# A change to a kernel

A Trainium2 kernel in raw Bass. Each change is traced through the code before it is run; then its result is given, and at the end why.

## The inputs

From the reference program:

~~~python
kernel_name = 'mk_xattn_seq_d1_seqx_r2_13e2b8'
_drawn_inputs = setup_inputs
def setup_inputs(seed: int=0):
    np.random.seed(seed)
    _w = jnp.asarray
    def _rec_inputs():
        import jax
        import jax.numpy as jnp
        _rk = jax.random.key(seed)
        x = -0.0002928 + 1 * jax.random.normal(jax.random.fold_in(_rk, 1), (8, 1024, 512), jnp.float32)
        _lenS = 1024 - jax.random.randint(jax.random.fold_in(_rk, 7), (8,), 0, max(1, 1024 // 4) + 1, jnp.int32)
        _lenS2 = 64 - jax.random.randint(jax.random.fold_in(_rk, 8), (8,), 0, max(1, 64 // 4) + 1, jnp.int32)
        _ctx_1024P = jax.random.normal(jax.random.fold_in(_rk, 11), (8, 16, 512), jnp.float32)
        _ctx_1024c = jax.random.dirichlet(jax.random.fold_in(_rk, 511), 0.3 * jnp.ones((16,), jnp.float32), (8, 64))
        _ctx_1024t = jnp.einsum('bsk,bkd->bsd', _ctx_1024c, _ctx_1024P)
        _ctx_1024t = _ctx_1024t * jax.lax.rsqrt(jnp.mean(jnp.square(_ctx_1024t)) + 1e-12) * 0.953939
        ctx_1024 = -1.39393e-06 + 0.999914 * (_ctx_1024t + 0.3 * jax.random.normal(jax.random.fold_in(_rk, 611), (8, 64, 512), jnp.float32))
        return (x, ctx_1024)
    x, ctx_1024 = _rec_inputs()
    def _L0_xattn_setup():
        import jax, jax.numpy as jnp
        import numpy as np
        D_MODEL = 512
        NUM_HEADS = 16
        D_K = D_MODEL // NUM_HEADS
        LN_EPS = 1e-05
        key = jax.random.key(seed)
        ks = jax.random.split(key, 9)
        B, S = (2, 1024)
        scale = 1.0 / np.sqrt(D_MODEL)
        return {'query': jax.random.normal(ks[0], (B, S, D_MODEL), jnp.float32), 'key': jax.random.normal(ks[1], (B, S, D_MODEL), jnp.float32), 'value': jax.random.normal(ks[2], (B, S, D_MODEL), jnp.float32), 'w_q': jax.random.normal(ks[3], (D_MODEL, D_MODEL), jnp.float32) * scale, 'w_k': jax.random.normal(ks[4], (D_MODEL, D_MODEL), jnp.float32) * scale, 'w_v': jax.random.normal(ks[5], (D_MODEL, D_MODEL), jnp.float32) * scale, 'w_o': jax.random.normal(ks[6], (D_MODEL, D_MODEL), jnp.float32) * scale, 'b_o': jnp.zeros((D_MODEL,), jnp.float32), 'ln_gamma': jnp.ones((D_MODEL,), jnp.float32), 'ln_beta': jnp.zeros((D_MODEL,), jnp.float32)}
    _L0_xattn_all = _L0_xattn_setup()
    _L0_xattn_in = {k: v for k, v in _L0_xattn_all.items() if k in ('w_q', 'w_k', 'w_v', 'w_o', 'b_o', 'ln_gamma', 'ln_beta')}
    del _L0_xattn_all
    return {'x': x, 'ctx_1024': ctx_1024, 'L0_xattn_w_q': _L0_xattn_in['w_q'], 'L0_xattn_w_k': _L0_xattn_in['w_k'], 'L0_xattn_w_v': _L0_xattn_in['w_v'], 'L0_xattn_w_o': _L0_xattn_in['w_o'], 'L0_xattn_b_o': _L0_xattn_in['b_o'], 'L0_xattn_ln_gamma': _L0_xattn_in['ln_gamma'], 'L0_xattn_ln_beta': _L0_xattn_in['ln_beta']}
def setup_inputs(seed=0):
    import zlib
    import numpy as np
    out = dict(_drawn_inputs(seed))
    spreads = {'L0_xattn_b_o': (0.0, 0.1),
     'L0_xattn_ln_gamma': (1.0, 0.2),
     'L0_xattn_ln_beta': (0.0, 0.1)}
    factors = {}
    for name, (base, spread) in spreads.items():
        noise = np.random.default_rng([zlib.crc32(name.encode()), seed]).standard_normal(out[name].shape)
        drawn = base * np.exp(spread * noise) if base else spread * noise
        out[name] = jnp.asarray(drawn.astype(out[name].dtype))
    for name, factor in factors.items():
        out[name] = (out[name] * factor).astype(out[name].dtype)
    return out
~~~

## The kernel

This version passes the check below. Parts that the changes do not touch are left out, as marked.

~~~python
from contextlib import ExitStack
import concourse.bass as bass
from concourse import mybir
def cross_attention_kernel(nc, xT, x, ctxT, wqT, wkT, wvT, woT, b_o, gamma, beta, out):
    fp32, fp32r = mybir.dt.float32, mybir.dt.float32r
    ALU, ACT, AX = mybir.AluOpType, mybir.ActivationFunctionType, mybir.AxisListType
    P = 128
    DM, ROWS = xT.shape
    CTX_ROWS = ctxT.shape[1]
    BATCHES, HEADS = 8, 16
    KEYS = CTX_ROWS // BATCHES
    DK = DM // HEADS
    KT = DM // P
    CHUNK = 512
    CHUNKS = ROWS // CHUNK
    G = KT
    SLOTS = CHUNKS * G
    TILES = ROWS // P
    PER_BATCH = SLOTS // BATCHES
    OUT_LAG = 7
    SPLIT_AHEAD = 5
    BY_VECTOR = (57, 58, 61, 63)
    WARM = 10
    SCALE = float(DK) ** -0.5
    EPS = 1e-5
    assert CHUNKS == 2 * BATCHES and 2 * KEYS == P and KT * P == DM and TILES == SLOTS and DK == 32
    def wait(eng, sem, value):
        if value > 0:
            eng.wait_ge(sem, value)
# ... lines 30 to 32 left out
    with ExitStack() as ctx:
        def sb(name, shape, dt, stack=ctx):
            return stack.enter_context(nc.sbuf_tensor(name, shape, dt))
        def sem(name):
            return ctx.enter_context(nc.semaphore(name))
        def tiled(names, dt, stack=ctx):
            return [sb(name, [P, KT, DM], dt, stack) for name in names]
# ... lines 40 to 43 left out
            wv_lo, wv_hi = tiled(("wv_lo", "wv_hi"), fp32r, first)
        z, y = (sb(n, [P, 4, DM], fp32) for n in ("z", "y"))
        wq_hi, wo_hi = tiled(("wq_hi", "wo_hi"), fp32r)
        keys_hi, keys_lo = (sb(n, [P, BATCHES, G, KEYS], fp32r) for n in ("keys_hi", "keys_lo"))
        values = sb("values", [P, BATCHES, G, 2, DK], fp32)
        ones = sb("ones", [P, DK], fp32)
        kbd_hi, kbd_lo = sb("kbd_hi", [P, 2, G, P], fp32r), sb("kbd_lo", [P, 2, G, P], fp32r)
        gamma_row, beta_row, bias_row = (sb(n, [P, DM], fp32) for n in ("gamma_row", "beta_row", "bias_row"))
        signs = sb("signs", [P, 2, KEYS], fp32)
        select = sb("select", [P, P], fp32r)
        xT_raw = sb("xT_raw", [P, KT, CHUNK], fp32)
        x_hi, x_lo = sb("x_hi", [P, 2, KT, CHUNK], fp32r), sb("x_lo", [P, 2, KT, CHUNK], fp32r)
        q_hi, q_lo = sb("q_hi", [P, 2, CHUNK], fp32r), sb("q_lo", [P, 2, CHUNK], fp32r)
        turned = sb("turned", [P, 2 * CHUNK], fp32)
        max_rows = sb("max_rows", [P, 2, CHUNK], fp32r)
        probs = sb("probs", [P, 2, 2, CHUNK], fp32)
# ... lines 60 to 75 left out
        def ps(name, banks):
            return ctx.enter_context(nc.psum_tensor(name, [P, banks, 512], fp32))
        ps_s, ps_q, ps_o = ps("ps_s", 6), ps("ps_q", 1), ps("ps_o", 1)
        def scores(n):
            return ps_s[:, 2 * (n % 3):2 * (n % 3) + 2, :]
        def context_and_sums(n):
            return scores(n)
# ... lines 83 to 86 left out
        def by_scalar(i):
            return i - sum(d < i for d in BY_VECTOR)
# ... lines 89 to 94 left out
        y_stored = [sem(f"y_stored{s}") for s in range(4)]
        keys_zeroed, consts_done, ones_done = sem("keys_zeroed"), sem("consts_done"), sem("ones_done")
        select_filled = sem("select_filled")
        first_keys_hi_done, first_keys_lo_done = sem("first_keys_hi_done"), sem("first_keys_lo_done")
        keys_product, keys_hi_done, keys_lo_done = sem("keys_product"), sem("keys_hi_done"), sem("keys_lo_done")
        values_product, even_values_done, odd_values_done = (
            sem("values_product"), sem("even_values_done"), sem("odd_values_done"))
        kbd_filled = [sem(f"kbd_filled{s}") for s in range(2)]
        ctx_hi_done, wk_hi_done, wq_hi_done, wv_hi_done, wo_hi_done = (
            sem(f"{n}_hi_done") for n in ("ctx", "wk", "wq", "wv", "wo"))
        ctx_lo_done, wk_lo_done, wq_lo_done, wv_lo_done, wo_lo_done = (
            sem(f"{n}_lo_done") for n in ("ctx", "wk", "wq", "wv", "wo"))
        x_hi_done, x_lo_done = sem("x_hi_done"), sem("x_lo_done")
        q_product, q_hi_done, q_lo_done = sem("q_product"), sem("q_hi_done"), sem("q_lo_done")
        scores_done, turned_done, half_max_done = sem("scores_done"), sem("turned_done"), sem("half_max_done")
        upper_max_done, row_max_done, max_hi_done = sem("upper_max_done"), sem("row_max_done"), sem("max_hi_done")
        max_lo_done, max_turned_done = sem("max_lo_done"), sem("max_turned_done")
# ... lines 112 to 114 left out
        c_product, log_sum_done, inverse_done, c_raw_done = (
            sem(n) for n in ("c_product", "log_sum_done", "inverse_done", "c_raw_done"))
# ... lines 117 to 122 left out
        mean_negated_done = sem("mean_negated_done")
        def key_blocks(t, s, j):
            return t[DK * j:DK * (j + 1), s, :, KEYS * (j % 2):KEYS * (j % 2 + 1)]
        def fill_keys(queue, b, part, j):
            t, bd = ((keys_hi, kbd_hi), (keys_lo, kbd_lo))[part]
            queue.dma_start(key_blocks(bd, b % 2, j).bitcast(fp32), t[DK * j:DK * (j + 1), b, :, :].bitcast(fp32)
                            ).then_inc(kbd_filled[b % 2], 16)
        def projected_values(parity, head):
            return ps_o[KEYS * parity:KEYS * (parity + 1), 0, :].rearrange(
                "k (g p h d) -> k g p h d", g=G, p=2, h=2)[:, :, :, head, :]
        block = ctx.enter_context(nc.Block())
        @block.sync
        def _(sp):
            def load(raw, k, src, loaded):
                sp.dma_start(raw[:, k, :], src[k, :, :]).then_inc(loaded[k], 16)
# ... lines 138 to 159 left out
            def load_x(i):
                wait(sp, z_done, i - 7)
                sp.dma_start(x_raw[:, i % 8, :], x[P * i:P * (i + 1), :]).then_inc(x_loaded[i % 8], 16)
            def fill_max_rows(n):
                sp.wait_ge(max_turned_done, n + 1)
                wait(sp, shifted_done, n - 1)
                for row in (0, 64):
                    sp.dma_start(max_rows[row:row + 8, n % 2, :].bitcast(fp32).rearrange("p (b j) -> p b j", j=32),
                                 max_turned[:, n % 2, :]).then_inc(max_rows_filled[n % 2], 16)
            def load_ahead(t):
                u = t + SPLIT_AHEAD + 3
                if u < SLOTS:
                    sp.wait_ge(x_lo_done, u - KT + 1)
                    load_xT(u)
            def next_keys(t):
                b, r = t // PER_BATCH + 1, t % PER_BATCH
                if b < BATCHES and r < 4:
                    if r == 0:
                        wait(sp, scores_done, t)
                    for f in (2 * r, 2 * r + 1):
                        fill_keys(sp, b, f // 4, f % 4)
            def store(i):
                if i in BY_VECTOR:
                    sp.wait_ge(last_y_done, BY_VECTOR.index(i) + 1)
                else:
                    sp.wait_ge(y_done, by_scalar(i) + 1)
                sp.dma_start(out[P * i:P * (i + 1), :], y[:, i % 4, :]).then_inc(y_stored[i % 4], 16)
            for quadrant, head in enumerate((0, 2, 1, 3)):
                sp.dma_start(wo_raw[DK * quadrant:DK * (quadrant + 1), :, :],
                             woT.rearrange("(k h d) n -> h d k n", k=KT, h=4)[head, :, :, :]).then_inc(wo_loaded, 16)
            sp.dma_start(bias_row[:, :], b_o.partition_broadcast(P)).then_inc(bias_loaded, 16)
            for row, src in ((gamma_row, gamma), (beta_row, beta)):
                sp.dma_start(row[:, :], src.partition_broadcast(P)).then_inc(gains_loaded, 16)
            for i in range(4):
                load_x(i)
            sp.wait_ge(keys_zeroed, 4)
            sp.wait_ge(keys_lo_done, G)
            for t in range(OUT_LAG):
                fill_max_rows(t)
                load_ahead(t)
# ... lines 200 to 208 left out
                fill_max_rows(t - 1)
                next_keys(t)
            fill_max_rows(SLOTS - 1)
            for i in (55, 56, 57, 58, 59, 60, 61, 63, 62):
                store(i)
            for s in range(4):
                sp.wait_ge(y_stored[s], 16 * TILES // 4)
        @block.tensor
        def _(pe):
            def three_passes(dst, pairs, first=True, last=True):
                passes = [p for (l_hi, l_lo), (r_hi, r_lo) in pairs
                          for p in ((l_lo, r_hi), (l_hi, r_lo), (l_hi, r_hi))]
# ... lines 221 to 223 left out
                return mm
            pe.wait_ge(keys_zeroed, 1)
            for _ in range(WARM):
                nc.tensor.matmul(ps_s[:, 5, :], kbd_hi[:, 0, 0, :], kbd_hi[:, 0, :, :], start=True, stop=True)
            for k in range(KT):
                pe.wait_ge(ctx_lo_done, k + 1)
                pe.wait_ge(wk_lo_done, k + 1)
                for g in range(G):
# ... lines 232 to 234 left out
                                      first=(k == 0), last=(k == KT - 1))
                    if k == KT - 1:
                        mm.then_inc(keys_product, 1)
            def project_queries(n):
                c, g = divmod(n, G)
                wait(pe, q_lo_done, n)
                if g == 0 and c > 0:
                    pe.wait_ge(x_lo_done, KT * (c + 1))
                for k in range(KT):
                    if n == 0:
                        pe.wait_ge(x_lo_done, k + 1)
                        pe.wait_ge(wq_lo_done, k + 1)
                    mm = three_passes(ps_q[:, 0, :], [
                        ((wq_hi[:, k, g * P:(g + 1) * P], wq_lo[:, k, g * P:(g + 1) * P]),
                         (x_hi[:, c % 2, k, :], x_lo[:, c % 2, k, :]))], first=(k == 0), last=(k == KT - 1))
                mm.then_inc(q_product, 1)
            def project_values(b2, ks):
# ... lines 252 to 260 left out
                                      first=(k == 0), last=(k == KT - 1))
                if ks[-1] == KT - 1:
                    mm.then_inc(values_product, 1)
            def score(n, steps=range(3)):
                b, g, s = n // PER_BATCH, n % G, n % 2
                if steps[0] == 0:
                    wait(pe, q_lo_done, n + 1)
                    if n == 0:
                        pe.wait_ge(first_keys_hi_done, 4)
                        pe.wait_ge(first_keys_lo_done, 4)
                    elif n % PER_BATCH == 0:
                        pe.wait_ge(kbd_filled[b % 2], 16 * 8 * ((b + 1) // 2))
                    wait(pe, c_raw_done, n - 2)
                passes = ((kbd_lo, q_hi), (kbd_hi, q_lo), (kbd_hi, q_hi))
                for step in steps:
                    lhs, rhs = passes[step]
                    for pair in range(2):
                        rows = slice(64 * pair, 64 * (pair + 1))
                        mm = nc.tensor.matmul(scores(n)[:, pair, :], lhs[rows, b % 2, g, :], rhs[rows, s, :],
                                              start=(step == 0), stop=(step == 2))
                if steps[-1] == 2:
                    mm.then_inc(scores_done, 1)
            def subtract_max(n):
                if n == 0:
                    pe.wait_ge(select_filled, 16 * 8)
                pe.wait_ge(max_rows_filled[n % 2], 32 * (n // 2 + 1))
                for pair in range(2):
                    rows = slice(64 * pair, 64 * (pair + 1))
                    mm = nc.tensor.matmul(scores(n)[:, pair, :], select[rows, :], max_rows[rows, n % 2, :],
                                          start=False, stop=True, skip_group_check=True)
                mm.then_inc(shifted_done, 1)
            def combine_values(n):
                b, g = n // PER_BATCH, n % G
                pe.wait_ge(exp_done, n + 1)
                if n == 0:
                    pe.wait_ge(ones_done, 1)
                if n % PER_BATCH == 0:
                    pe.wait_ge(odd_values_done if b % 2 else even_values_done, 2 * (b // 2 + 1))
                for what in range(2):
                    for pair in range(2):
                        for head in range(2):
                            rows, col = slice(64 * head, 64 * (head + 1)), 64 * (what ^ head) + 32 * pair
                            mm = nc.tensor.matmul(context_and_sums(n)[col:col + DK, what, :],
                                                  ones[rows, :] if what else values[rows, b, g, pair, :],
                                                  probs[rows, n % 2, pair, :], start=True, stop=True)
                mm.then_inc(c_product, 1)
            def project_output(i, ks=range(KT)):
                c, t = divmod(i, G)
                rows = slice(t * P, (t + 1) * P)
                if ks[0] == 0:
                    if i == TILES - OUT_LAG:
                        pe.wait_ge(q_lo_done, SLOTS)
                    elif i >= TILES - 2:
                        pe.wait_ge(c_raw_done, 62)
                    elif i < TILES - OUT_LAG:
                        pe.wait_ge(z_done, i)
# ... lines 317 to 328 left out
            def project_both(n, i, second):
                qc, g = divmod(n, G)
                oc, t = divmod(i, G)
                lower, upper = slice(0, 64), slice(64, 128)
                dims, tile = slice(g * P, (g + 1) * P), slice(t * P, (t + 1) * P)
                w, x_ = (wq_hi, wq_lo), (x_hi, x_lo)
                cx, wo = (c_hi[oc % 2], c_lo[oc % 2]), (wo_hi, wo_lo)
                def query(half, k, step):
                    l, r = ((1, 0), (0, 1), (0, 0))[step]
                    return nc.tensor.matmul(ps_q[:, 0, :], w[l][half, k, dims], x_[r][half, qc % 2, k, :],
                                            start=(half is lower and k == 0 and step == 0),
                                            stop=(half is upper and k == KT - 1 and step == 2))
                def output(half, k, step):
                    l, r = ((1, 0), (0, 1), (0, 0))[step]
                    return nc.tensor.matmul(ps_o[:, 0, :], cx[l][half, k, tile], wo[r][half, k, :],
                                            start=(half is upper and k == 0 and step == 0),
                                            stop=(half is lower and k == KT - 1 and step == 2))
                if not second:
                    if i == 0:
                        pe.wait_ge(wo_lo_done, KT)
                        pe.wait_ge(even_values_done, 2 * KT)
                        pe.wait_ge(odd_values_done, 2 * KT)
                    wait(pe, z_done, i)
                    wait(pe, q_lo_done, n)
                    for k in range(KT):
                        if t == 0:
                            pe.wait_ge(c_lo_done, G * oc + k + 1)
                        if g == 0:
                            pe.wait_ge(x_lo_done, KT * qc + k + 1)
                        for step in range(3):
                            query(lower, k, step)
                            mm = output(upper, k, step)
                    mm.then_inc(first_halves_done, 1)
                else:
                    pe.wait_ge(first_halves_done, i + 1)
                    for k in range(KT):
                        for step in range(3):
                            mm_q, mm_o = query(upper, k, step), output(lower, k, step)
                            if k == KT - 1 and step == 2:
                                mm_q.then_inc(q_product, 1)
                                mm_o.then_inc(o_product, 1)
# ... lines 370 to 386 left out
            for t in range(OUT_LAG, SLOTS - 1):
                project_both(t + 1, t - OUT_LAG, False)
                subtract_max(t - 2)
                score(t, range(1))
                project_both(t + 1, t - OUT_LAG, True)
                score(t, range(1, 3))
                combine_values(t - 2)
            subtract_max(61)
            project_output(56, range(KT))
# ... lines 396 to 413 left out
        def _(act):
            nc.scalar.preload_act_table_set("natural_log_exp_and_others")
            def to_hi(dst, src):
                return nc.scalar.activation(dst, src, ACT.Copy)
            def split_hi(hi, raw, k, loaded, done):
                act.wait_ge(loaded[k], 16)
                to_hi(hi[:, k, :], raw[:, k, :]).then_inc(done, 1)
            def split_x(u):
                c, k = divmod(u, KT)
                act.wait_ge(xT_loaded[k], 16 * (c + 1))
                if k == 0:
                    wait(act, q_product, KT * (c - 1))
                to_hi(x_hi[:, c % 2, k, :], xT_raw[:, k, :]).then_inc(x_hi_done, 1)
            def even_values(b2):
                act.wait_ge(values_product, b2 + 1)
                for head in range(2):
                    to_hi(values[64 * head:64 * (head + 1), 2 * b2, :, :, :], projected_values(0, head)
                          ).then_inc(even_values_done, 1)
            def queries_to_hi(n):
                wait(act, scores_done, n - 1)
                act.wait_ge(q_product, n + 1)
                to_hi(q_hi[:, n % 2, :], ps_q[:, 0, :]).then_inc(q_hi_done, 1)
            def negate_max(n):
                act.wait_ge(row_max_done, n + 1)
                wait(act, max_turned_done, n)
                nc.scalar.activation(max_hl[:, 1, :], max_hl[:, 0, :].bitcast(fp32), ACT.Identity, scale=-1.0
                                     ).then_inc(max_hi_done, 1)
            def log_sums(n):
                act.wait_ge(c_product, n + 1)
                wait(act, c_raw_done, n)
                nc.scalar.activation(inverse[0:64, :], context_and_sums(n)[64:128, 1, :], ACT.Ln)
                nc.scalar.activation(inverse[64:128, :], context_and_sums(n)[0:64, 1, :], ACT.Ln).then_inc(log_sum_done, 1)
            def invert_sums(n):
                act.wait_ge(log_sum_done, n + 1)
                nc.scalar.activation(inverse[:, :], inverse[:, :], ACT.Exp, scale=-1.0).then_inc(inverse_done, 1)
            def context_to_hi(n):
                c, g = divmod(n, G)
                if n == 0:
                    act.wait_ge(keys_product, G)
                if n == G:
                    act.wait_ge(values_product, KT)
                if g == 0:
                    wait(act, o_product, G * (c - 1))
                act.wait_ge(c_raw_done, n + 1)
                to_hi(c_hi[c % 2][:, g, :], c_raw[:, :]).then_inc(c_hi_done, 1)
            def invert_deviation(i):
                s = i % 8
                act.wait_ge(mean_var_done, i + 1)
                wait(act, normed_done, i - 7)
                nc.scalar.activation(log_var[:, s:s + 1], mean_var[:, s, 1:2], ACT.Ln, bias=eps_column[:, :]
                                     ).then_inc(log_var_done, 1)
                act.wait_ge(log_var_done, i + 1)
                nc.scalar.activation(rstd[:, s:s + 1], log_var[:, s:s + 1], ACT.Exp, scale=-0.5
                                     ).then_inc(rstd_done, 1)
            def normalise(i):
                s, c = i % 4, i % 8
                act.wait_ge(shift_done, by_scalar(i) + 1)
                wait(act, y_stored[s], 16 * (i // 4))
                nc.scalar.activation(y[:, s, :], z[:, s, :], ACT.Identity, bias=shift[:, c:c + 1],
                                     scale=rstd[:, c:c + 1]).then_inc(normed_done, 1)
            def shift_mean(i):
                c = i % 8
                nc.scalar.activation(shift[:, c:c + 1], mean_var[:, c, 0:1], ACT.Identity, scale=-1.0
                                     ).then_inc(mean_negated_done, 1)
                act.wait_ge(mean_negated_done, by_scalar(i) - by_scalar(59) + 1)
                act.wait_ge(rstd_done, i + 1)
                nc.scalar.activation(shift[:, c:c + 1], shift[:, c:c + 1], ACT.Identity, scale=rstd[:, c:c + 1]
                                     ).then_inc(shift_done, 1)
            def exponentiate(n):
                act.wait_ge(shifted_done, n + 1)
                wait(act, c_product, n - 1)
                nc.scalar.activation(probs[:, n % 2, :, :], scores(n), ACT.Exp,
                                     scale=SCALE).then_inc(exp_done, 1)
# ... lines 487 to 490 left out
                split_hi(wq_hi, wq_raw, k, wq_loaded, wq_hi_done)
            for u in range(KT):
                split_x(u)
            for g in range(G):
                act.wait_ge(keys_product, g + 1)
                to_hi(keys_hi[:, :, g, :], ps_s[:, g, :].rearrange("p (b k) -> p b k", k=KEYS)).then_inc(keys_hi_done, 1)
            act.wait_ge(keys_zeroed, 4)
            act.wait_ge(keys_hi_done, G)
            for j in range(4):
                to_hi(key_blocks(kbd_hi, 0, j), keys_hi[DK * j:DK * (j + 1), 0, :, :].bitcast(fp32)
                      ).then_inc(first_keys_hi_done, 1)
            queries_to_hi(0)
            for u in range(KT, SPLIT_AHEAD):
                split_x(u)
            for t in range(OUT_LAG):
# ... lines 506 to 511 left out
                    exponentiate(t - 2)
                if t >= 3:
                    context_to_hi(t - 3)
                    queries_to_hi(t + 1)
                split_x(t + SPLIT_AHEAD)
                if 2 <= t < 2 + KT:
                    if t == 2:
                        act.wait_ge(wo_loaded, 16 * 4)
                    to_hi(wo_hi[:, t - 2, :], wo_raw[:, t - 2, :]).then_inc(wo_hi_done, 1)
                if t < 3:
                    queries_to_hi(t + 1)
                    negate_max(t)
                if t % 2 == 0:
                    even_values(t // 2)
            for t in range(OUT_LAG, SLOTS - 1):
                i = t - OUT_LAG - 1
                if i >= 1:
                    normalise(i - 1)
                log_sums(t - 3)
                invert_sums(t - 3)
                if t + SPLIT_AHEAD < SLOTS:
                    split_x(t + SPLIT_AHEAD)
                negate_max(t - 1)
                exponentiate(t - 2)
                context_to_hi(t - 3)
                if i >= 0:
                    invert_deviation(i)
                queries_to_hi(t + 1)
            normalise(54)
            log_sums(60)
            invert_sums(60)
            exponentiate(61)
            context_to_hi(60)
            invert_deviation(55)
            negate_max(62)
# ... lines 547 to 573 left out
        def _(dve):
            def to_lo(dst, whole, hi):
                return nc.vector.tensor_tensor(dst, whole, hi.bitcast(fp32), ALU.subtract)
            def split_lo(raw, hi, lo, k, hi_done, lo_done):
                dve.wait_ge(hi_done, k + 1)
                to_lo(lo[:, k, :], raw[:, k, :], hi[:, k, :]).then_inc(lo_done, 1)
            def odd_values(b2):
                dve.wait_ge(values_product, b2 + 1)
                for head in range(2):
                    nc.vector.tensor_copy(values[64 * head:64 * (head + 1), 2 * b2 + 1, :, :, :],
                                          projected_values(1, head)).then_inc(odd_values_done, 1)
            def queries_to_lo(n):
                dve.wait_ge(q_hi_done, n + 1)
                to_lo(q_lo[:, n % 2, :], ps_q[:, 0, :], q_hi[:, n % 2, :]).then_inc(q_lo_done, 1)
            for t in (kbd_hi, kbd_lo):
                for half in range(2):
                    nc.vector.memset(t[:, half, :, :].bitcast(fp32), 0.0).then_inc(keys_zeroed, 1)
            for k in range(KT):
                split_lo(ctx_raw, ctx_hi, ctx_lo, k, ctx_hi_done, ctx_lo_done)
                split_lo(wk_raw, wk_hi, wk_lo, k, wk_hi_done, wk_lo_done)
            for k in range(KT):
                split_lo(wq_raw, wq_hi, wq_lo, k, wq_hi_done, wq_lo_done)
            for k in range(KT):
                dve.wait_ge(x_hi_done, k + 1)
                to_lo(x_lo[:, 0, k, :], xT_raw[:, k, :], x_hi[:, 0, k, :]).then_inc(x_lo_done, 1)
            for g in range(G):
                dve.wait_ge(keys_hi_done, g + 1)
                to_lo(keys_lo[:, :, g, :], ps_s[:, g, :].rearrange("p (b k) -> p b k", k=KEYS), keys_hi[:, :, g, :]
                      ).then_inc(keys_lo_done, 1)
            for j in range(4):
                dims = slice(DK * j, DK * (j + 1))
                to_lo(key_blocks(kbd_lo, 0, j), ps_s[dims, 0:G, 0:KEYS], keys_hi[dims, 0, :, :]
                      ).then_inc(first_keys_lo_done, 1)
            queries_to_lo(0)
            def turn_scores(n):
                dve.wait_ge(scores_done, n + 1)
                nc.vector.transpose(turned[:, :], scores(n).rearrange("p b r -> p (b r)")
                                    ).then_inc(turned_done, 1)
            def half_maxima(n):
                dve.wait_ge(turned_done, n + 1)
                nc.vector.tensor_reduce(half_max[:, 0, :], turned[:, :].rearrange("p (b i) -> p b i", i=32),
                                        axis=AX.X, op=ALU.max).then_inc(half_max_done, 1)
            def fold_halves(n):
                dve.wait_ge(half_max_done, n + 1)
                if n == 0:
                    dve.wait_ge(consts_done, 1)
                for first in (0, 64):
                    nc.vector.tensor_reduce(half_max[first:first + 32, 1, :],
                                            half_max[first + 32:first + 64, 0, :].unsqueeze(2),
                                            axis=AX.X, op=ALU.max).then_inc(upper_max_done, 1)
                dve.wait_ge(upper_max_done, 2 * (n + 1))
                wait(dve, max_hi_done, n)
                nc.vector.tensor_reduce(max_hl[:, 0, :].bitcast(fp32), half_max[:, :, :].rearrange("p h b -> p b h"),
                                        axis=AX.X, op=ALU.max).then_inc(row_max_done, 1)
            def turn_max(n):
                dve.wait_ge(max_hi_done, n + 1)
                for first in (0, 64):
                    nc.vector.tensor_reduce(max_hl[first + 32:first + 64, 1, :].bitcast(fp32),
                                            max_hl[first:first + 32, :, :].bitcast(fp32).rearrange("p h b -> p b h"),
                                            axis=AX.X, op=ALU.add).then_inc(max_lo_done, 1)
                dve.wait_ge(max_lo_done, 2 * (n + 1))
                if n >= 2:
                    dve.wait_ge(max_rows_filled[n % 2], 32 * (n // 2))
                nc.vector.transpose(max_turned[:, n % 2, :], max_hl[:, 1, :].bitcast(fp32)).then_inc(max_turned_done, 1)
            def divide(n):
                dve.wait_ge(inverse_done, n + 1)
                wait(dve, c_lo_done, n)
                nc.vector.tensor_tensor(c_raw[:, :], context_and_sums(n)[:, 0, :], inverse[:, :], ALU.mult).then_inc(c_raw_done, 1)
            def add_residual(i):
                dve.wait_ge(o_product, i + 1)
                dve.wait_ge(x_biased, i + 1)
                if i - 4 in BY_VECTOR:
                    dve.wait_ge(last_scaled_done, BY_VECTOR.index(i - 4) + 1)
                elif i >= 4:
                    dve.wait_ge(normed_done, by_scalar(i - 4) + 1)
                nc.vector.tensor_tensor(z[:, i % 4, :], out_bank(i), x_raw[:, i % 8, :], ALU.add).then_inc(z_done, 1)
            def statistics(i):
                dve.wait_ge(z_done, i + 1)
                nc.vector.bn_stats(stats[:, i % 8, :], z[:, i % 4, :]).then_inc(stats_done, 1)
                dve.wait_ge(stats_done, i + 1)
                wait(dve, shift_done, i - 7)
                nc.vector.bn_aggr(mean_var[:, i % 8, :], stats[:, i % 8, :]).then_inc(mean_var_done, 1)
# ... lines 656 to 672 left out
            for t in range(OUT_LAG):
                if t >= 4:
                    turn_max(t - 1)
                if t >= 3:
                    divide(t - 3)
                    queries_to_lo(t + 1)
                turn_scores(t)
                if t == OUT_LAG - 1:
                    odd_values(t // 2)
                half_maxima(t)
                fold_halves(t)
                if t < 3:
                    queries_to_lo(t + 1)
                    turn_max(t)
                if t % 2 == 0 and t < OUT_LAG - 1:
                    odd_values(t // 2)
            for t in range(OUT_LAG, SLOTS - 2):
                i = t - OUT_LAG
                if i >= 1:
                    turn_scores(t - 1)
                    half_maxima(t - 1)
                divide(t - 3)
                if i >= 1:
                    fold_halves(t - 1)
                    statistics(i - 1)
                turn_max(t - 1)
                add_residual(i)
                queries_to_lo(t + 1)
            turn_scores(61)
            half_maxima(61)
            divide(59)
            fold_halves(61)
            turn_max(61)
            statistics(54)
            add_residual(55)
            queries_to_lo(63)
            statistics(55)
            turn_scores(62)
            divide(60)
# ... lines 712 to 747 left out
        def _(pool):
# ... lines 749 to 761 left out
            def split_x(u):
                c, k = divmod(u, KT)
                pool.wait_ge(x_hi_done, u + 1)
                if u == KT:
                    pool.wait_ge(x_lo_done, KT)
                nc.gpsimd.tensor_tensor(x_lo[:, c % 2, k, :], xT_raw[:, k, :],
                                        x_hi[:, c % 2, k, :].bitcast(fp32), ALU.subtract).then_inc(x_lo_done, 1)
            def context_to_lo(n):
                c, g = divmod(n, G)
                pool.wait_ge(c_hi_done, n + 1)
                nc.gpsimd.tensor_tensor(c_lo[c % 2][:, g, :], c_raw[:, :], c_hi[c % 2][:, g, :].bitcast(fp32),
                                        ALU.subtract).then_inc(c_lo_done, 1)
            def add_bias(i):
                if i == 0:
                    pool.wait_ge(bias_loaded, 16)
                pool.wait_ge(x_loaded[i % 8], 16 * (i // 8 + 1))
                nc.gpsimd.tensor_tensor(x_raw[:, i % 8, :], x_raw[:, i % 8, :], bias_row[:, :], ALU.add
                                        ).then_inc(x_biased, 1)
            def shift_mean(i):
                s = i % 8
                pool.wait_ge(rstd_done, i + 1)
                wait(pool, normed_done, i - 7)
                nc.gpsimd.tensor_scalar(shift[:, s:s + 1], mean_var[:, s, 0:1], rstd[:, s:s + 1], -1.0,
                                        ALU.mult, ALU.mult).then_inc(shift_done, 1)
            def scale(i):
                s = i % 4
                if i == 0:
                    pool.wait_ge(gains_loaded, 32)
                pool.wait_ge(normed_done, by_scalar(i) + 1)
                nc.gpsimd.tensor_tensor(y[:, s, :], y[:, s, :], gamma_row[:, :], ALU.mult).then_inc(scaled_done, 1)
                pool.wait_ge(scaled_done, by_scalar(i) + 1)
                nc.gpsimd.tensor_tensor(y[:, s, :], y[:, s, :], beta_row[:, :], ALU.add).then_inc(y_done, 1)
# ... lines 794 to 807 left out
            for t in range(OUT_LAG, SLOTS - 1):
                i = t - OUT_LAG - 1
                if i >= 1:
                    scale(i - 1)
                if t + SPLIT_AHEAD < SLOTS:
                    split_x(t + SPLIT_AHEAD)
                add_bias(t - 1)
                context_to_lo(t - 3)
                if i >= 0:
                    shift_mean(i)
            scale(54)
# ... lines 819 to 829 left out
def kernel(x, ctx_1024, L0_xattn_w_q, L0_xattn_w_k, L0_xattn_w_v, L0_xattn_w_o, L0_xattn_b_o,
# ... lines 831 to 835 left out
    rows = x.reshape(-1, x.shape[-1])
# ... lines 837 to 844 left out
    args = [nc.dram_tensor(name, a.shape, mybir.dt.from_np(a.dtype), kind="ExternalInput").ap()
            for name, a in arrays.items()]
    out = nc.dram_tensor("out", rows.shape, mybir.dt.from_np(rows.dtype), kind="ExternalOutput").ap()
# ... lines 848 to 851 left out
~~~

## The check

Each version is built for the chip and then run in the instruction-level simulator with its race detector on. The run must end, and the outputs must be finite and agree with the reference within bounds. A version can fail by a data race, a semaphore race, a deadlock, NaN or inf, wrong values, a read of memory that it has not written, or a refusal by the build. The simulator fills memory that was never written with NaN and refuses most reads of bytes that still belong to an earlier tile.

## Change 1, to the kernel above

~~~diff
--- before.py
+++ after.py
@@ -20,7 +20,7 @@
     OUT_LAG = 7
     SPLIT_AHEAD = 5
     BY_VECTOR = (57, 58, 61, 63)
-    WARM = 10
+    WARM = 5
     SCALE = float(DK) ** -0.5
     EPS = 1e-5
     assert CHUNKS == 2 * BATCHES and 2 * KEYS == P and KT * P == DM and TILES == SLOTS and DK == 32
@@ -44,16 +44,16 @@
             wv_lo, wv_hi = tiled(("wv_lo", "wv_hi"), fp32r, first)
         z, y = (sb(n, [P, 4, DM], fp32) for n in ("z", "y"))
         wq_hi, wo_hi = tiled(("wq_hi", "wo_hi"), fp32r)
-        keys_hi, keys_lo = (sb(n, [P, BATCHES, G, KEYS], fp32r) for n in ("keys_hi", "keys_lo"))
+        keys = sb("keys", [P, BATCHES, G, KEYS], fp32)
         values = sb("values", [P, BATCHES, G, 2, DK], fp32)
         ones = sb("ones", [P, DK], fp32)
-        kbd_hi, kbd_lo = sb("kbd_hi", [P, 2, G, P], fp32r), sb("kbd_lo", [P, 2, G, P], fp32r)
+        kbd = sb("kbd", [P, 2, G, P], fp32)
         gamma_row, beta_row, bias_row = (sb(n, [P, DM], fp32) for n in ("gamma_row", "beta_row", "bias_row"))
         signs = sb("signs", [P, 2, KEYS], fp32)
         select = sb("select", [P, P], fp32r)
         xT_raw = sb("xT_raw", [P, KT, CHUNK], fp32)
         x_hi, x_lo = sb("x_hi", [P, 2, KT, CHUNK], fp32r), sb("x_lo", [P, 2, KT, CHUNK], fp32r)
-        q_hi, q_lo = sb("q_hi", [P, 2, CHUNK], fp32r), sb("q_lo", [P, 2, CHUNK], fp32r)
+        q = sb("q", [P, 2, CHUNK], fp32)
         turned = sb("turned", [P, 2 * CHUNK], fp32)
         max_rows = sb("max_rows", [P, 2, CHUNK], fp32r)
         probs = sb("probs", [P, 2, 2, CHUNK], fp32)
@@ -95,8 +95,8 @@
         y_stored = [sem(f"y_stored{s}") for s in range(4)]
         keys_zeroed, consts_done, ones_done = sem("keys_zeroed"), sem("consts_done"), sem("ones_done")
         select_filled = sem("select_filled")
-        first_keys_hi_done, first_keys_lo_done = sem("first_keys_hi_done"), sem("first_keys_lo_done")
-        keys_product, keys_hi_done, keys_lo_done = sem("keys_product"), sem("keys_hi_done"), sem("keys_lo_done")
+        first_keys_even_done, first_keys_odd_done = sem("first_keys_even_done"), sem("first_keys_odd_done")
+        keys_product, even_keys_done, odd_keys_done = sem("keys_product"), sem("even_keys_done"), sem("odd_keys_done")
         values_product, even_values_done, odd_values_done = (
             sem("values_product"), sem("even_values_done"), sem("odd_values_done"))
         kbd_filled = [sem(f"kbd_filled{s}") for s in range(2)]
@@ -105,7 +105,7 @@
         ctx_lo_done, wk_lo_done, wq_lo_done, wv_lo_done, wo_lo_done = (
             sem(f"{n}_lo_done") for n in ("ctx", "wk", "wq", "wv", "wo"))
         x_hi_done, x_lo_done = sem("x_hi_done"), sem("x_lo_done")
-        q_product, q_hi_done, q_lo_done = sem("q_product"), sem("q_hi_done"), sem("q_lo_done")
+        q_product, q_copied = sem("q_product"), sem("q_copied")
         scores_done, turned_done, half_max_done = sem("scores_done"), sem("turned_done"), sem("half_max_done")
         upper_max_done, row_max_done, max_hi_done = sem("upper_max_done"), sem("row_max_done"), sem("max_hi_done")
         max_lo_done, max_turned_done = sem("max_lo_done"), sem("max_turned_done")
@@ -123,10 +123,8 @@
         mean_negated_done = sem("mean_negated_done")
         def key_blocks(t, s, j):
             return t[DK * j:DK * (j + 1), s, :, KEYS * (j % 2):KEYS * (j % 2 + 1)]
-        def fill_keys(queue, b, part, j):
-            t, bd = ((keys_hi, kbd_hi), (keys_lo, kbd_lo))[part]
-            queue.dma_start(key_blocks(bd, b % 2, j).bitcast(fp32), t[DK * j:DK * (j + 1), b, :, :].bitcast(fp32)
-                            ).then_inc(kbd_filled[b % 2], 16)
+        def fill_keys(queue, b, j):
+            queue.dma_start(key_blocks(kbd, b % 2, j), keys[DK * j:DK * (j + 1), b, :, :]).then_inc(kbd_filled[b % 2], 16)
         def projected_values(parity, head):
             return ps_o[KEYS * parity:KEYS * (parity + 1), 0, :].rearrange(
                 "k (g p h d) -> k g p h d", g=G, p=2, h=2)[:, :, :, head, :]
@@ -176,8 +174,7 @@
                 if b < BATCHES and r < 4:
                     if r == 0:
                         wait(sp, scores_done, t)
-                    for f in (2 * r, 2 * r + 1):
-                        fill_keys(sp, b, f // 4, f % 4)
+                    fill_keys(sp, b, r)
             def store(i):
                 if i in BY_VECTOR:
                     sp.wait_ge(last_y_done, BY_VECTOR.index(i) + 1)
@@ -192,8 +189,9 @@
                 sp.dma_start(row[:, :], src.partition_broadcast(P)).then_inc(gains_loaded, 16)
             for i in range(4):
                 load_x(i)
-            sp.wait_ge(keys_zeroed, 4)
-            sp.wait_ge(keys_lo_done, G)
+            sp.wait_ge(keys_zeroed, 2)
+            sp.wait_ge(even_keys_done, G // 2)
+            sp.wait_ge(odd_keys_done, G // 2)
             for t in range(OUT_LAG):
                 fill_max_rows(t)
                 load_ahead(t)
@@ -209,7 +207,7 @@
                 fill_max_rows(t - 1)
                 next_keys(t)
             fill_max_rows(SLOTS - 1)
-            for i in (55, 56, 57, 58, 59, 60, 61, 63, 62):
+            for i in (55, 56, 57, 58, 59, 60, 61, 62, 63):
                 store(i)
             for s in range(4):
                 sp.wait_ge(y_stored[s], 16 * TILES // 4)
@@ -224,7 +222,7 @@
                 return mm
             pe.wait_ge(keys_zeroed, 1)
             for _ in range(WARM):
-                nc.tensor.matmul(ps_s[:, 5, :], kbd_hi[:, 0, 0, :], kbd_hi[:, 0, :, :], start=True, stop=True)
+                nc.tensor.matmul(ps_s[:, 5, :], kbd[:, 0, 0, :], kbd[:, 0, :, :], start=True, stop=True)
             for k in range(KT):
                 pe.wait_ge(ctx_lo_done, k + 1)
                 pe.wait_ge(wk_lo_done, k + 1)
@@ -235,9 +233,11 @@
                                       first=(k == 0), last=(k == KT - 1))
                     if k == KT - 1:
                         mm.then_inc(keys_product, 1)
+            def queries_left(n):
+                wait(pe, q_copied, n + 1)
             def project_queries(n):
                 c, g = divmod(n, G)
-                wait(pe, q_lo_done, n)
+                queries_left(n - 1)
                 if g == 0 and c > 0:
                     pe.wait_ge(x_lo_done, KT * (c + 1))
                 for k in range(KT):
@@ -261,24 +261,23 @@
                                       first=(k == 0), last=(k == KT - 1))
                 if ks[-1] == KT - 1:
                     mm.then_inc(values_product, 1)
-            def score(n, steps=range(3)):
+            def score(n, halves=range(2)):
                 b, g, s = n // PER_BATCH, n % G, n % 2
-                if steps[0] == 0:
-                    wait(pe, q_lo_done, n + 1)
+                if halves[0] == 0:
+                    wait(pe, q_copied, n + 1)
                     if n == 0:
-                        pe.wait_ge(first_keys_hi_done, 4)
-                        pe.wait_ge(first_keys_lo_done, 4)
+                        pe.wait_ge(first_keys_even_done, 2)
+                        pe.wait_ge(first_keys_odd_done, 2)
                     elif n % PER_BATCH == 0:
-                        pe.wait_ge(kbd_filled[b % 2], 16 * 8 * ((b + 1) // 2))
+                        pe.wait_ge(kbd_filled[b % 2], 16 * 4 * ((b + 1) // 2))
                     wait(pe, c_raw_done, n - 2)
-                passes = ((kbd_lo, q_hi), (kbd_hi, q_lo), (kbd_hi, q_hi))
-                for step in steps:
-                    lhs, rhs = passes[step]
+                for half in halves:
+                    rows = slice(CHUNK // 2 * half, CHUNK // 2 * (half + 1))
                     for pair in range(2):
-                        rows = slice(64 * pair, 64 * (pair + 1))
-                        mm = nc.tensor.matmul(scores(n)[:, pair, :], lhs[rows, b % 2, g, :], rhs[rows, s, :],
-                                              start=(step == 0), stop=(step == 2))
-                if steps[-1] == 2:
+                        dims = slice(64 * pair, 64 * (pair + 1))
+                        mm = nc.tensor.matmul(scores(n)[:, pair, rows], kbd[dims, b % 2, g, :], q[dims, s, rows],
+                                              start=True, stop=True)
+                if halves[-1] == 1:
                     mm.then_inc(scores_done, 1)
             def subtract_max(n):
                 if n == 0:
@@ -309,7 +308,7 @@
                 rows = slice(t * P, (t + 1) * P)
                 if ks[0] == 0:
                     if i == TILES - OUT_LAG:
-                        pe.wait_ge(q_lo_done, SLOTS)
+                        queries_left(SLOTS - 1)
                     elif i >= TILES - 2:
                         pe.wait_ge(c_raw_done, 62)
                     elif i < TILES - OUT_LAG:
@@ -349,7 +348,7 @@
                         pe.wait_ge(even_values_done, 2 * KT)
                         pe.wait_ge(odd_values_done, 2 * KT)
                     wait(pe, z_done, i)
-                    wait(pe, q_lo_done, n)
+                    queries_left(n - 1)
                     for k in range(KT):
                         if t == 0:
                             pe.wait_ge(c_lo_done, G * oc + k + 1)
@@ -389,7 +388,7 @@
                 subtract_max(t - 2)
                 score(t, range(1))
                 project_both(t + 1, t - OUT_LAG, True)
-                score(t, range(1, 3))
+                score(t, range(1, 2))
                 combine_values(t - 2)
             subtract_max(61)
             project_output(56, range(KT))
@@ -429,10 +428,10 @@
                 for head in range(2):
                     to_hi(values[64 * head:64 * (head + 1), 2 * b2, :, :, :], projected_values(0, head)
                           ).then_inc(even_values_done, 1)
-            def queries_to_hi(n):
+            def copy_queries(n):
                 wait(act, scores_done, n - 1)
                 act.wait_ge(q_product, n + 1)
-                to_hi(q_hi[:, n % 2, :], ps_q[:, 0, :]).then_inc(q_hi_done, 1)
+                nc.scalar.activation(q[:, n % 2, :], ps_q[:, 0, :], ACT.Copy).then_inc(q_copied, 1)
             def negate_max(n):
                 act.wait_ge(row_max_done, n + 1)
                 wait(act, max_turned_done, n)
@@ -491,15 +490,16 @@
                 split_hi(wq_hi, wq_raw, k, wq_loaded, wq_hi_done)
             for u in range(KT):
                 split_x(u)
-            for g in range(G):
+            for g in range(0, G, 2):
                 act.wait_ge(keys_product, g + 1)
-                to_hi(keys_hi[:, :, g, :], ps_s[:, g, :].rearrange("p (b k) -> p b k", k=KEYS)).then_inc(keys_hi_done, 1)
-            act.wait_ge(keys_zeroed, 4)
-            act.wait_ge(keys_hi_done, G)
-            for j in range(4):
-                to_hi(key_blocks(kbd_hi, 0, j), keys_hi[DK * j:DK * (j + 1), 0, :, :].bitcast(fp32)
-                      ).then_inc(first_keys_hi_done, 1)
-            queries_to_hi(0)
+                nc.scalar.activation(keys[:, :, g, :], ps_s[:, g, :].rearrange("p (b k) -> p b k", k=KEYS), ACT.Copy
+                                     ).then_inc(even_keys_done, 1)
+            act.wait_ge(keys_zeroed, 1)
+            act.wait_ge(keys_product, G)
+            for j in (0, 2):
+                nc.scalar.activation(key_blocks(kbd, 0, j), ps_s[DK * j:DK * (j + 1), 0:G, 0:KEYS], ACT.Copy
+                                     ).then_inc(first_keys_even_done, 1)
+            copy_queries(0)
             for u in range(KT, SPLIT_AHEAD):
                 split_x(u)
             for t in range(OUT_LAG):
@@ -512,34 +512,34 @@
                     exponentiate(t - 2)
                 if t >= 3:
                     context_to_hi(t - 3)
-                    queries_to_hi(t + 1)
+                    copy_queries(t + 1)
                 split_x(t + SPLIT_AHEAD)
                 if 2 <= t < 2 + KT:
                     if t == 2:
                         act.wait_ge(wo_loaded, 16 * 4)
                     to_hi(wo_hi[:, t - 2, :], wo_raw[:, t - 2, :]).then_inc(wo_hi_done, 1)
                 if t < 3:
-                    queries_to_hi(t + 1)
+                    copy_queries(t + 1)
                     negate_max(t)
                 if t % 2 == 0:
                     even_values(t // 2)
             for t in range(OUT_LAG, SLOTS - 1):
                 i = t - OUT_LAG - 1
+                log_sums(t - 3)
+                invert_sums(t - 3)
                 if i >= 1:
                     normalise(i - 1)
-                log_sums(t - 3)
-                invert_sums(t - 3)
                 if t + SPLIT_AHEAD < SLOTS:
                     split_x(t + SPLIT_AHEAD)
+                exponentiate(t - 2)
                 negate_max(t - 1)
-                exponentiate(t - 2)
                 context_to_hi(t - 3)
+                copy_queries(t + 1)
                 if i >= 0:
                     invert_deviation(i)
-                queries_to_hi(t + 1)
-            normalise(54)
             log_sums(60)
             invert_sums(60)
+            normalise(54)
             exponentiate(61)
             context_to_hi(60)
             invert_deviation(55)
@@ -582,12 +582,8 @@
                 for head in range(2):
                     nc.vector.tensor_copy(values[64 * head:64 * (head + 1), 2 * b2 + 1, :, :, :],
                                           projected_values(1, head)).then_inc(odd_values_done, 1)
-            def queries_to_lo(n):
-                dve.wait_ge(q_hi_done, n + 1)
-                to_lo(q_lo[:, n % 2, :], ps_q[:, 0, :], q_hi[:, n % 2, :]).then_inc(q_lo_done, 1)
-            for t in (kbd_hi, kbd_lo):
-                for half in range(2):
-                    nc.vector.memset(t[:, half, :, :].bitcast(fp32), 0.0).then_inc(keys_zeroed, 1)
+            for half in range(2):
+                nc.vector.memset(kbd[:, half, :, :], 0.0).then_inc(keys_zeroed, 1)
             for k in range(KT):
                 split_lo(ctx_raw, ctx_hi, ctx_lo, k, ctx_hi_done, ctx_lo_done)
                 split_lo(wk_raw, wk_hi, wk_lo, k, wk_hi_done, wk_lo_done)
@@ -596,15 +592,13 @@
             for k in range(KT):
                 dve.wait_ge(x_hi_done, k + 1)
                 to_lo(x_lo[:, 0, k, :], xT_raw[:, k, :], x_hi[:, 0, k, :]).then_inc(x_lo_done, 1)
-            for g in range(G):
-                dve.wait_ge(keys_hi_done, g + 1)
-                to_lo(keys_lo[:, :, g, :], ps_s[:, g, :].rearrange("p (b k) -> p b k", k=KEYS), keys_hi[:, :, g, :]
-                      ).then_inc(keys_lo_done, 1)
-            for j in range(4):
-                dims = slice(DK * j, DK * (j + 1))
-                to_lo(key_blocks(kbd_lo, 0, j), ps_s[dims, 0:G, 0:KEYS], keys_hi[dims, 0, :, :]
-                      ).then_inc(first_keys_lo_done, 1)
-            queries_to_lo(0)
+            for g in range(1, G, 2):
+                dve.wait_ge(keys_product, g + 1)
+                nc.vector.tensor_copy(keys[:, :, g, :], ps_s[:, g, :].rearrange("p (b k) -> p b k", k=KEYS)
+                                      ).then_inc(odd_keys_done, 1)
+            for j in (1, 3):
+                nc.vector.tensor_copy(key_blocks(kbd, 0, j), ps_s[DK * j:DK * (j + 1), 0:G, 0:KEYS]
+                                      ).then_inc(first_keys_odd_done, 1)
             def turn_scores(n):
                 dve.wait_ge(scores_done, n + 1)
                 nc.vector.transpose(turned[:, :], scores(n).rearrange("p b r -> p (b r)")
@@ -675,14 +669,12 @@
                     turn_max(t - 1)
                 if t >= 3:
                     divide(t - 3)
-                    queries_to_lo(t + 1)
                 turn_scores(t)
                 if t == OUT_LAG - 1:
                     odd_values(t // 2)
                 half_maxima(t)
                 fold_halves(t)
                 if t < 3:
-                    queries_to_lo(t + 1)
                     turn_max(t)
                 if t % 2 == 0 and t < OUT_LAG - 1:
                     odd_values(t // 2)
@@ -690,22 +682,21 @@
                 i = t - OUT_LAG
                 if i >= 1:
                     turn_scores(t - 1)
-                    half_maxima(t - 1)
                 divide(t - 3)
                 if i >= 1:
+                    half_maxima(t - 1)
                     fold_halves(t - 1)
+                turn_max(t - 1)
+                if i >= 1:
                     statistics(i - 1)
-                turn_max(t - 1)
                 add_residual(i)
-                queries_to_lo(t + 1)
             turn_scores(61)
+            divide(59)
             half_maxima(61)
-            divide(59)
             fold_halves(61)
             turn_max(61)
             statistics(54)
             add_residual(55)
-            queries_to_lo(63)
             statistics(55)
             turn_scores(62)
             divide(60)
@@ -811,8 +802,8 @@
                     scale(i - 1)
                 if t + SPLIT_AHEAD < SLOTS:
                     split_x(t + SPLIT_AHEAD)
+                context_to_lo(t - 3)
                 add_bias(t - 1)
-                context_to_lo(t - 3)
                 if i >= 0:
                     shift_mean(i)
             scale(54)
~~~

### Trace

1. The diff in order.
- WARM goes from 10 to 5, which changes only the warm-up count into `ps_s[:, 5, :]`.
- `keys_hi/keys_lo`, `kbd_hi/kbd_lo` and `q_hi/q_lo` become the single fp32 buffers `keys`, `kbd` and `q`; SBUF shrinks.
- Semaphores: `first_keys_even_done/odd_done`, `even_keys_done/odd_keys_done` and `q_copied` replace the hi/lo ones.
- `fill_keys` issues one DMA per `j`; `next_keys` issues one per `r`.
- SP's start waits become `keys_zeroed` 2, even 2, odd 2. The final store order becomes 62, 63.
- PE: `queries_left` is added. `score` changes from three passes to two column halves of 256, each with `start=True, stop=True`.
- ACT: `copy_queries`, even `g` keys copies and first-key copies straight from PSUM; the main loop is reordered.
- DVE: two memsets, odd `g` keys copies, first keys for `j` 1 and 3; `queries_to_lo` is gone and the loop is reordered.
- Pool: `context_to_lo` moves before `add_bias`.

2. Does the warm-up read valid bytes? The DVE's first memset fills `kbd[:, 0]` and increments `keys_zeroed` to 1; PE has `pe.wait_ge(keys_zeroed, 1)` and reads only half 0, 512 columns. ACT's overwrite of half 0 comes after `act.wait_ge(keys_product, G)`, whose matmuls follow the warm-up in PE program order. The DVE's copies follow `keys_product` 4 too. Closed.

3. The `kbd_filled` counts. PER_BATCH is 64/8 = 8. Each batch has r = 0..3, one DMA of 16 each, so 64. For b=1 the wait is 64*(2//2) = 64 on semaphore 1; b=2 gives 64*(3//2) = 64 on semaphore 0; b=7 gives 64*4 = 256, after batches 1, 3, 5, 7. Counts agree. Is slot reuse safe? At t=8, b=2, `wait(sp, scores_done, t)` requires slots 0..7 finished, and those were the readers of `kbd[:, 0]`. The calls for batch 1 fall in left-out lines. The source `keys` is covered by the waits for 2 even and 2 odd copies. Closed on the printed lines.

4. `q` reuse. `copy_queries(n)` writes `q[:, n % 2, :]` after `scores_done >= n-1`, meaning slots 0..n-2 are done; the slot's earlier reader is n-2. `ps_q` is rewritten by `project_both(n)` after `queries_left(n - 1)`, that is `q_copied >= n`, so the copy of n-1 is complete. At n = 63 the copy is issued in the last trip of ACT's main loop, t = 62. `project_output` for i = 57 waits `queries_left(63)`, that is 64 copies. No shortage appears in printed lines.

5. Could ACT's new order deadlock? Trip t=20: `log_sums(17)` needs `c_product` 18, from `combine_values(17)` in PE trip 19. `exponentiate(18)` needs `subtract_max(18)`, fed by `negate_max(18)` of ACT trip 19. `negate_max(19)` needs `fold_halves(19)`, after `divide(17)`, which needs `inverse_done` 18, issued earlier in this trip. `copy_queries(21)` needs PE's second halves, behind `score(20, range(1))`, which waits `c_raw_done` 18, from `divide(17)`. `invert_deviation(12)` needs `statistics(12)`, which the DVE reaches after `turn_max(19)`. No cycle. At t=7, `i` is -1 and only the attention chain runs.

6. Do the first-key copies meet another engine in a PSUM bank? ACT, after `keys_product >= 4`, reads `ps_s[DK * j:DK * (j + 1), 0:G, 0:KEYS]`, j = 0 and 2: quadrants 0 and 2 of banks 0..3. The DVE, released by the same `keys_product` 4, reads all of bank 3 into `keys[:, :, 3, :]`. Nothing makes ACT wait for `odd_keys_done`, and symmetrically the DVE's j = 1, 3 reads do not wait for ACT's even copies. The Trainium skill, on its page PSUM — Partial Sum Buffer, says that two engines reading one bank and quadrant at the same time collide too. So an unordered read against read exists. Neither side writes those bytes, and whether the two reads land in the same cycle depends on timing. It stays a possible fault.

7. The ACT writes and DVE writes into `kbd[:, 0]` are on disjoint partitions (0-31, 64-95 against 32-63, 96-127). PE waits both semaphores for 2. The memset of half 0 is ordered before the DVE's writes through PE: PE waits `keys_zeroed` 1 before the matmuls that raise `keys_product`, and the DVE waits `keys_product` 4 before it writes; ACT waits `keys_zeroed` 1. Off-diagonal columns remain zero. Closed.

8. The flags in `score`. Slot n, pair 0, bank `2*(n%3)`. Half 0: `scores(n)[:, 0, 0:256]`, `start=True`. Half 1: `scores(n)[:, 0, 256:512]`, `start=True`. Does the second start disturb the first half? The same PSUM page states that such a matmul clears the written bits of the whole 2 KiB bank in the quadrants it writes, not just its own columns, and leaves data in place. The output spans 128 partitions (kbd's last dimension), so all four quadrants. After half 1, columns 256..511 have bits set; columns 0..255 keep scores but have bits clear.

9. Who depends on those bits? `subtract_max(n)` writes `scores(n)[:, pair, :]`, all 512 columns, with `start=False`, intending to add the negated maximum. In columns 256..511 it adds. In columns 0..255 the bits are clear, so it overwrites: the score is replaced by minus the maximum alone. Does another matmul set those bits between? For slot 20, between the score in trip 20 and `subtract_max(20)` in trip 22, PE touches `ps_q`, `ps_o`, and scores of slots 21 and 22 in other banks (n%3 differs), plus `combine_values` of 18 and 19, in the banks of 18 and 19. None touches slot 20's banks. `skip_group_check=True` leaves no group check at this matmul. In the old code, only step 0 started, over all 512 columns, and bits stayed set.

10. The result. `turn_scores(n)` reads data correctly, so the maximum is right. `exponentiate` then gives exp(-SCALE*max) equal for all 64 keys of a head in the first 256 queries of each chunk slot. The sums are positive and moderate, Ln and Exp stay finite, and the attention becomes a plain mean of values. Half of all query rows, in every slot, get uniform attention; LayerNorm then carries a plain difference. Nothing produces NaN.

11. Remaining reorders. Pool's `context_to_lo(t - 3)` waits `c_hi_done`, and `add_bias` waits its own load. DVE `statistics` still waits `z_done`. Storing 62 before 63 only changes which wait SP meets first; its producers do not need SP afterwards, and `y_stored` totals of 256 per slot remain. Closed.

12. Weighing: the lost accumulation in step 9 happens on every schedule and slot. The read-read bank overlap of step 6 is earlier but depends on how reads are treated. The forecast is finite wrong values.

Verdict before the run: it gives wrong values (chance of passing: 10 in 100).

### Result

The version failed with a data race.

~~~text
PsumBankConflict: PSUM bank conflict (core 0): DVE READ(ps_s) and the earlier Activation READ(ps_s) both use PSUM bank 0, partitions 32-63, and nothing orders them: the earlier instruction is Activation instruction #17 and engine DVE is only synchronized with Activation instructions through #16.
Prior Instruction I-5295 : ACT Activation wait:S[keys_product]>=1 out=[dt.float32@keys_set:[[2048, 128], [256, 8], [1, 64]]] in=[dt.float32@ps_s_set:[[3072, 128], [1, 512]], 0, 1, 0] func=ActivationFunctionType.Copy  update:S[even_keys_done]++1
Current Instruction I-7091 : DVE TensorCopy out=[dt.float32@kbd_set+32832:[[1024, 32], [128, 4], [1, 64]]] in=[dt.float32@ps_s_set+98304:[[3072, 32], [512, 4], [1, 64]]]  update:S[first_keys_odd_done]++1
~~~

## Trying a fix

Step 6 found this bank overlap: the DVE's `j = 1` read in I-7091 is not ordered after Activation instruction #17, I-5295. Each engine must wait for the other's two whole-bank copies. Steps 8 and 9 name a hidden second fault, so `score` is split by bank instead.

~~~diff
--- before.py
+++ after.py
@@ -272,10 +272,8 @@
                         pe.wait_ge(kbd_filled[b % 2], 16 * 4 * ((b + 1) // 2))
                     wait(pe, c_raw_done, n - 2)
-                for half in halves:
-                    rows = slice(CHUNK // 2 * half, CHUNK // 2 * (half + 1))
-                    for pair in range(2):
-                        dims = slice(64 * pair, 64 * (pair + 1))
-                        mm = nc.tensor.matmul(scores(n)[:, pair, rows], kbd[dims, b % 2, g, :], q[dims, s, rows],
-                                              start=True, stop=True)
+                for pair in halves:
+                    dims = slice(64 * pair, 64 * (pair + 1))
+                    mm = nc.tensor.matmul(scores(n)[:, pair, :], kbd[dims, b % 2, g, :], q[dims, s, :],
+                                          start=True, stop=True)
                 if halves[-1] == 1:
                     mm.then_inc(scores_done, 1)
@@ -496,4 +494,5 @@
                                      ).then_inc(even_keys_done, 1)
             act.wait_ge(keys_zeroed, 1)
+            act.wait_ge(odd_keys_done, G // 2)
             act.wait_ge(keys_product, G)
             for j in (0, 2):
@@ -597,4 +596,5 @@
                 nc.vector.tensor_copy(keys[:, :, g, :], ps_s[:, g, :].rearrange("p (b k) -> p b k", k=KEYS)
                                       ).then_inc(odd_keys_done, 1)
+            dve.wait_ge(even_keys_done, G // 2)
             for j in (1, 3):
                 nc.vector.tensor_copy(key_blocks(kbd, 0, j), ps_s[DK * j:DK * (j + 1), 0:G, 0:KEYS]
~~~

Each engine issues its own two whole-bank copies before its own crossed wait, so the crossed waits form no cycle; the later reads use different quadrants. Each score bank now gets one full-width starting matmul, leaving every written bit set for `subtract_max`. The calls with `range(1)` and `range(1, 2)` still cover both banks, and `scores_done` still rises once per slot. The remaining risk is a second conflict among the reordered calls or in left-out tail lines. Chance of passing: 87 in 100.

The patched version passed the check.

The run confirms that the two crossed waits and the split of `score` by bank together pass; neither hunk was run alone, and the patched version was not run on a chip. The waits cure the reported fault by ordering the shared quadrants. The `score` hunk gives up the column halves: the matmuls of one pair now all come before those of the other. No other printed place needs the same mend.

## Why change 1 failed

The rule that decides the case is on the Trainium skill's page PSUM — Partial Sum Buffer: two engines on one bank and quadrant must be ordered, reads against reads included.

In the first kernel, `dve.wait_ge(keys_hi_done, g + 1)` put every DVE key read behind ACT's copy of that bank, and ACT's own first-key copies read `keys_hi` in SBUF.

A chip would be harmed where the reads overlap: the page measured `PSUM_COLLISION` and wrong data for ScalarE reads with VectorE reads. Whether this pair overlaps in time was not run.

The trace in hindsight. Step 6 found the fault, including the reported direction: "the DVE's j = 1, 3 reads do not wait for ACT's even copies". It then discounted it because "whether the two reads land in the same cycle depends on timing", and step 12 added "depends on how reads are treated". Both had already been answered. The PSUM page counts reads, and a detector that looks for accesses which "nothing orders" needs no coincidence in time. The waits on `keys_product` name a PE increment, so the missing order exists on every schedule. The key copies also precede the first `score`, so the race is met first.

The fault of steps 8 and 9, the second `start=True` in each bank, was not run, since the check stopped earlier. By the page's zero-region rule it likely stands, taking `start` as the page's `first_mm`. The patched version lacks it: one `start=True` matmul covers `scores(n)[:, pair, :]` per pair. Step 9 has one slip that does not change its conclusion: in trip 22 `subtract_max(t - 2)` comes before `score(t, range(1))`, so the scores of slot 22 are not yet issued at that point, and `subtract_max(19)` of trip 21, in the banks of slot 19, is missing from its list.

To carry over. When a change splits PSUM copies between ScalarE and VectorE, list for each bank and 32-partition quadrant every access by both engines, reads included. Where both engines appear, require a chain of waits, direct or through other engines, that starts the later access after the earlier one has completed. A shared wait on PE's semaphore orders neither against the other.
